# A change to a kernel

A Trainium2 kernel in Tile for eight cores. Each change is traced through the code before it is run; then its result is given, and at the end why.

## The inputs

From the reference program:

~~~python
kernel_name = 'mk_prb_d1_jaxref_r8_5d4ddb'
_drawn_inputs = setup_float32
def setup_float32(seed: int=0):
    np.random.seed(seed)
    _w = jnp.asarray
    def _L0_attn_setup():
        import jax, jax.numpy as jnp
        import numpy as np
        B, S, D = (2, 256, 128)
        H, DH = (16, 64)
        SCALE = DH ** (-0.5)
        key = jax.random.key(0)
        ks = jax.random.split(key, 5)
        def w(k, shape):
            return jax.random.normal(k, shape, dtype=jnp.float32) * 0.02
        return {'x': jax.random.normal(ks[0], (B, S, D), dtype=jnp.float32), 'Wq': w(ks[1], (D, H * DH)), 'Wk': w(ks[2], (D, H * DH)), 'Wv': w(ks[3], (D, H * DH)), 'Wo': w(ks[4], (H * DH, D)), 'bo': jnp.zeros((D,), dtype=jnp.float32)}
    _L0_attn_in = _L0_attn_setup()
    def _L0_ffn_setup():
        import jax, jax.numpy as jnp
        import numpy as np
        B, T, D, E = (4, 128, 128, 8)
        HD = 4 * D
        key = jax.random.key(0)
        k1, k2, k3, k4 = jax.random.split(key, 4)
        std = 0.5 * D ** (-0.5)
        bound = 3.0 ** 0.5 * std
        x = jax.random.normal(k1, (B, T, D), dtype=jnp.float32)
        router_w = jax.random.normal(k2, (E, D), dtype=jnp.float32) * 0.02
        expert_fc = jax.random.uniform(k3, (E, D, HD), dtype=jnp.float32, minval=-bound, maxval=bound)
        expert_proj = jax.random.normal(k4, (E, D, HD), dtype=jnp.float32) * 0.02
        return {'x': x, 'router_w': router_w, 'expert_fc': expert_fc, 'expert_proj': expert_proj}
    _L0_ffn_in = _L0_ffn_setup()
    _d = {'L0_attn_x': _L0_attn_in['x'], 'L0_attn_Wq': _L0_attn_in['Wq'], 'L0_attn_Wk': _L0_attn_in['Wk'], 'L0_attn_Wv': _L0_attn_in['Wv'], 'L0_attn_Wo': _L0_attn_in['Wo'], 'L0_attn_bo': _L0_attn_in['bo'], 'L0_ffn_router_w': _L0_ffn_in['router_w'], 'L0_ffn_expert_fc': _L0_ffn_in['expert_fc'], 'L0_ffn_expert_proj': _L0_ffn_in['expert_proj']}
    _x0 = _d['L0_attn_x']
    _d['L0_attn_x'] = jax.random.normal(jax.random.fold_in(jax.random.key(0), 1), (1, 2048, 128), dtype=_x0.dtype)
    del _x0
    return _d
def setup_float32(seed=0):
    import zlib
    import numpy as np
    out = dict(_drawn_inputs(seed))
    spreads = {'L0_attn_bo': (0.0, 0.316)}
    factors = {'L0_attn_Wq': 8.0, 'L0_attn_Wk': 8.0, 'L0_attn_Wv': 8.0, 'L0_attn_Wo': 8.0}
    for name, (base, spread) in spreads.items():
        noise = np.random.default_rng([zlib.crc32(name.encode()), seed]).standard_normal(out[name].shape)
        drawn = base * np.exp(spread * noise) if base else spread * noise
        out[name] = jnp.asarray(drawn.astype(out[name].dtype))
    for name, factor in factors.items():
        out[name] = (out[name] * factor).astype(out[name].dtype)
    return out
def setup_inputs():
    return {k: jnp.asarray(v).astype(jnp.bfloat16) for k, v in setup_float32(0).items()}
~~~

## The kernel

This version passes the check below.

~~~python
import concourse.bass as bass
from concourse import mybir
from concourse.masks import make_identity
BF = mybir.dt.bfloat16
F32 = mybir.dt.float32
ALU = mybir.AluOpType
ACTF = mybir.ActivationFunctionType
AX = mybir.AxisListType
ENG = mybir.EngineType
CORES = ("core_a", "core_b", "hbm")
GROUP = [list(range(8))]
def input_shard_spec():
    return {
        "L0_attn_x": (None, CORES, None),
        "L0_attn_Wq": (None, CORES),
        "L0_attn_Wk": (None, CORES),
        "L0_attn_Wv": (None, CORES),
        "L0_ffn_expert_proj": (CORES, None, None),
    }
def sync_dep(tc, later, earlier, why):
    tc.add_manual_dep(later.ins, earlier.ins.name,
                      mybir.DependencyInfo(mybir.DependencyClass.Sync, mybir.DependencyReason.DATA), reason=why)
def kernel(tc, ins, outs):
    nc = tc.nc
    out = outs[0]
    x, wq, wk, wv = (ins["L0_attn_" + n] for n in ("x", "Wq", "Wk", "Wv"))
    wo, bo = ins["L0_attn_Wo"], ins["L0_attn_bo"]
    rw, fc, proj = (ins["L0_ffn_" + n] for n in ("router_w", "expert_fc", "expert_proj"))
    with tc.sbuf_pool(name="const", bufs=1) as cp, tc.sbuf_pool(name="work", bufs=2) as wp, \
            tc.sbuf_pool(name="pp", bufs=6) as pp, \
            tc.psum_pool(name="ps", bufs=3) as ps, tc.psum_pool(name="pa", bufs=1) as pa, \
            tc.manual_schedule(engines={ENG.PE, ENG.Activation, ENG.DVE}):
        def C(shape, dt, name):
            return cp.tile(shape, dt, name=name)
        def S(dt=F32):
            return ps.tile([128, 2, 512 if dt == F32 else 1024], dt, name="S", tag="S")
        def gather(dst, src):
            with tc.collective(replica_groups=GROUP, shared_outs=[dst], sems=1) as cc:
                inc = cc.remote_dma_broadcast_einops(dst, src, remote_sem=cc.sems[0], repeat="R p f -> S p R f")
                cc.wait_inc(cc.sems[0], inc, acquire=[dst])
        def alltoall(dst, src):
            with tc.collective(replica_groups=GROUP, shared_outs=[dst], sems=1) as cc:
                inc = cc.remote_dma_broadcast_einops(dst, src, remote_sem=cc.sems[0], rearrange="R p S f -> S p R f")
                cc.wait_inc(cc.sems[0], inc, acquire=[dst])
        xt = [C([128, 128], BF, f"xt{t}") for t in range(2)]
        wk_s, wq_s, wv_s = C([128, 128], BF, "wk_s"), C([128, 128], BF, "wq_s"), C([128, 128], BF, "wv_s")
        nc.sync.dma_start(out=xt[0][:], in_=x[0, 0:128])
        nc.scalar.dma_start(out=xt[1][:], in_=x[0, 128:256])
        nc.sync.dma_start(out=wk_s[:], in_=wk[:, :])
        nc.scalar.dma_start(out=wq_s[:], in_=wq[:, :])
        nc.sync.dma_start(out=wv_s[:], in_=wv[:, :])
        rw_s = C([8, 128], BF, "rw_s")
        nc.sync.dma_start(out=rw_s[:], in_=rw[:, :])
        pj_s = C([128, 512], BF, "pj_s")
        nc.sync.dma_start(out=pj_s[:], in_=proj[0])
        ident = C([128, 128], BF, "ident")
        make_identity(nc, ident[:])
        identf = C([8, 8], F32, "identf")
        make_identity(nc, identf[:])
        iota8 = C([128, 8], F32, "iota8")
        nc.gpsimd.iota(iota8[:], pattern=[[1, 8]], base=0, channel_multiplier=0,
                       allow_small_or_imprecise_dtypes=True)
        v1 = C([128, 16, 2, 65], BF, "v1")
        nc.gpsimd.memset(v1[:, :, :, 64:65], 1.0)
        eps = C([128, 1], F32, "eps")
        nc.vector.memset(eps[:], 1e-5)
        xall = [C([128, 8, 128], BF, f"xall{t}") for t in range(2)]
        pjt = C([128, 8, 512], BF, "pjt")
        kT = C([128, 2048], BF, "kT")
        qT = C([128, 8, 256], BF, "qT")
        otr = [C([128, 8, 128], BF, f"otr{t}") for t in range(2)]
        yall = [C([128, 8, 128], BF, f"yall{t}") for t in range(2)]
        accf = C([128, 2, 128], F32, "accf")
        mask = C([128, 2, 8], F32, "mask")
        xown = C([128, 2, 128], BF, "xown")
        xtp = S(BF)
        sqrts = []
        evac = []
        for t in range(2):
            st = wp.tile([128, 6], F32, name="st")
            mv = wp.tile([128, 2], F32, name="mv")
            nc.vector.bn_stats(out=st[:], in_=xt[t][:])
            nc.vector.bn_aggr(out=mv[:], in_=st[:])
            sd = wp.tile([128, 1], F32, name="sd")
            nc.scalar.activation(sd[:], mv[:, 1:2], ACTF.Sqrt, bias=eps[:])
            rstd = wp.tile([128, 1], F32, name="rstd")
            nc.vector.reciprocal(rstd[:], sd[:])
            xn = wp.tile([128, 128], BF, name="xn")
            nc.vector.tensor_scalar(out=xn[:], in0=xt[t][:], scalar1=mv[:, 0:1], scalar2=rstd[:],
                                    op0=ALU.subtract, op1=ALU.mult)
            nc.tensor.transpose(xtp[:, t, 0:128], xn[:], ident[:])
            evac.append(nc.vector.tensor_copy(xown[:, t], xtp[:, t, 0:128]))
            gather(xall[t][:], xown[:, t])
        warm = wp.tile([128, 1], F32, name="warm")
        nc.scalar.activation(warm[:], eps[:], ACTF.Exp)
        bo_b = C([128, 128], BF, "bo_b")
        wo_s = C([128, 8, 128], BF, "wo_s")
        fc_s = [C([128, 2, 512], BF, f"fc_s{i}") for i in range(4)]
        late = [nc.sync.dma_start(out=fc_s[i][:], in_=fc[2 * i:2 * i + 2].rearrange("e d h -> d e h")) for i in range(4)]
        late.append(nc.sync.dma_start(out=bo_b[:], in_=bo[:].unsqueeze(0).broadcast_to([128, 128])))
        late.append(nc.sync.dma_start(out=wo_s[:], in_=wo.rearrange("(r p) d -> p r d", p=128)))
        for d in late:
            sync_dep(tc, d, evac[1], "the exchange of the tokens goes first on the DMA engines")
        pjp = S(BF)
        for c in range(4):
            nc.tensor.transpose(pjp[:, 0, c * 128:(c + 1) * 128], pj_s[:, c * 128:(c + 1) * 128], ident[:])
        pjo = C([128, 512], BF, "pjo")
        nc.vector.tensor_copy(pjo[:], pjp[:, 0, 0:512])
        gather(pjt[:], pjo[:])
        rsum = wp.tile([8, 1], F32, name="rsum")
        nc.vector.tensor_reduce(out=rsum[:], in_=rw_s[:], axis=AX.X, op=ALU.add)
        nc.vector.tensor_scalar_mul(rsum[:], rsum[:], 1.0 / 128)
        rwc = wp.tile([8, 128], F32, name="rwc")
        nc.vector.tensor_scalar(out=rwc[:], in0=rw_s[:], scalar1=rsum[:], scalar2=None, op0=ALU.subtract)
        rp = S()
        nc.tensor.transpose(rp[:, 0, 0:8], rwc[:], identf[:])
        rwT = C([128, 8], F32, "rwT")
        nc.vector.tensor_copy(rwT[:], rp[:, 0, 0:8])
        xrp = S(BF)
        for t in range(2):
            nc.tensor.transpose(xrp[:, 0, t * 128:(t + 1) * 128], xt[t][:], ident[:])
        xraw = C([128, 256], F32, "xraw")
        nc.vector.tensor_copy(xraw[:], xrp[:, 0, 0:256])
        def routing():
            lg = S()
            for t in range(2):
                nc.tensor.matmul(lg[:, t, 0:8], lhsT=xraw[:, t * 128:(t + 1) * 128], rhs=rwT[:], start=True, stop=True)
            lgs = wp.tile([128, 2, 8], F32, name="lgs")
            nc.vector.tensor_copy(lgs[:], lg[:, :, 0:8])
            mx8 = wp.tile([128, 2, 8], F32, name="mx8")
            ix8 = wp.tile([128, 2, 8], mybir.dt.uint32, name="ix8")
            ixf = wp.tile([128, 2], F32, name="ixf")
            for t in range(2):
                nc.vector.max(out=mx8[:, t], in_=lgs[:, t])
                nc.vector.max_index(out=ix8[:, t], in_max=mx8[:, t], in_values=lgs[:, t])
            nc.vector.tensor_copy(ixf[:], ix8[:, :, 0])
            for t in range(2):
                nc.vector.tensor_scalar(out=mask[:, t], in0=iota8[:], scalar1=ixf[:, t:t + 1], scalar2=None,
                                        op0=ALU.is_equal)
            for t in range(2):
                nc.vector.tensor_tensor(accf[:, t], xt[t][:], bo_b[:], op=ALU.add)
        def q_mm(s, b, o, j):
            nc.tensor.matmul(s[:, b, o:o + 256], lhsT=wq_s[:], rhs=xall[j // 4][:, :, 32 * (j % 4):32 * (j % 4) + 32],
                             start=(o == 0), stop=True, skip_group_check=True)
        def q_block(js):
            s = S()
            for i, j in enumerate(js):
                q_mm(s, i // 2, (i % 2) * 256, j)
            for i, j in enumerate(js):
                nc.vector.tensor_copy(qT[:, j], s[:, i // 2, (i % 2) * 256:(i % 2) * 256 + 256])
        def k_mm(s, b, o, k0, nk):
            t, r = k0 // 8, k0 % 8
            nc.tensor.matmul(s[:, b, o:o + nk * 128], lhsT=wk_s[:],
                             rhs=xall[t][:, r:r + nk].rearrange("p r f -> p (r f)"),
                             start=(o == 0), stop=True, skip_group_check=True)
        def k_copy(s, b, o, k0, nk):
            nc.vector.tensor_copy(kT[:, k0 * 128:(k0 + nk) * 128], s[:, b, o:o + nk * 128])
        def v_block(k0):
            s = S()
            for i in range(8):
                k = k0 + i
                nc.tensor.matmul(s[:, i // 4, (i % 4) * 128:(i % 4) * 128 + 128], lhsT=xall[k // 8][:, k % 8], rhs=wv_s[:],
                                 start=(i % 4 == 0), stop=True, skip_group_check=True)
            for i in range(0, 8, 2):
                nc.vector.tensor_copy(v1[:, k0 + i:k0 + i + 2, :, 0:64],
                                      s[:, i // 4, (i % 4) * 128:(i % 4) * 128 + 256].rearrange("p (k h d) -> p k h d", k=2, h=2))
        sS, pS, accs = {}, {}, {}
        def QK(n):
            j, kk = n // 8, n % 8
            s = sS[n] = S()
            for i in range(2):
                k = kk * 2 + i
                for h in range(2):
                    hs = slice(64 * h, 64 * h + 64)
                    nc.tensor.matmul(s[:, h, i * 256:(i + 1) * 256], lhsT=kT[hs, k * 128:(k + 1) * 128],
                                     rhs=qT[hs, j], start=(i == 0), stop=True, skip_group_check=True)
        def EXP(n):
            p = pS[n] = pp.tile([128, 2, 512], BF, name="p")
            nc.scalar.activation(p[:], sS.pop(n)[:], ACTF.Exp, scale=0.125)
        def PV(n):
            j, kk = n // 8, n % 8
            if kk == 0:
                accs[j] = pa.tile([128, 2, 512], F32, name="acc")
            acc, p = accs[j], pS.pop(n)
            for i in range(2):
                k = kk * 2 + i
                for h in range(2):
                    for u in range(2):
                        for rb in range(2):
                            rs = slice(64 * rb, 64 * rb + 64)
                            c = (h * 2 + u) * 65
                            nc.tensor.matmul(acc[:, rb, c:c + 65],
                                             lhsT=p[rs, h, i * 256 + u * 128:i * 256 + (u + 1) * 128],
                                             rhs=v1[rs, k, h, :],
                                             start=(k == 0 and h == 0 and u == 0), stop=(k == 15),
                                             skip_group_check=True)
        ons = {}
        def normalise(j):
            acc = accs.pop(j)
            half = wp.tile([128, 260], F32, name="half")
            nc.vector.tensor_copy(half[:], acc[:, 0, 0:260])
            osum = wp.tile([128, 4, 65], F32, name="osum")
            nc.vector.tensor_tensor(osum[:].rearrange("p a b -> p (a b)"), acc[:, 1, 0:260], half[:], op=ALU.add)
            rl = wp.tile([128, 4, 1], F32, name="rl")
            nc.vector.reciprocal(rl[:], osum[:, :, 64:65])
            on = ons[j] = wp.tile([128, 2, 2, 64], BF, name="on")
            nc.vector.tensor_tensor(on[:].rearrange("p u h d -> p h u d"),
                                    osum[:, :, 0:64].rearrange("p (h u) d -> p h u d", h=2),
                                    rl[:].rearrange("p (h u) o -> p h u o", h=2).broadcast_to([128, 2, 2, 64]),
                                    op=ALU.mult)
        hqs = {}
        def expert_h(e):
            s = S()
            for c in range(4):
                nc.tensor.matmul(s[:, c // 2, (c % 2) * 256:(c % 2) * 256 + 256],
                                 lhsT=fc_s[e // 2][:, e % 2, c * 128:(c + 1) * 128],
                                 rhs=xown[:].rearrange("p t f -> p (t f)"),
                                 start=(c % 2 == 0), stop=True, skip_group_check=True)
            hr = wp.tile([128, 2, 512], BF, name="hr")
            for b in range(2):
                nc.vector.tensor_scalar_max(hr[:, b], s[:, b], 0.0)
            hq = hqs[e] = wp.tile([128, 4, 256], BF, name="hq")
            nc.gpsimd.tensor_tensor(hq[:].rearrange("p c f -> p (c f)"), hr[:].rearrange("p b f -> p (b f)"),
                                    hr[:].rearrange("p b f -> p (b f)"), op=ALU.mult)
        def finish(j, e):
            s = S()
            if j is not None:
                on = ons.pop(j)
                for u in range(2):
                    nc.tensor.matmul(s[:, 0, u * 128:(u + 1) * 128], lhsT=on[:, u].rearrange("p h d -> p (h d)"),
                                     rhs=ident[:], start=(u == 0), stop=True, skip_group_check=True)
            if e is not None:
                hq = hqs.pop(e)
                for t in range(2):
                    for c in range(4):
                        nc.tensor.matmul(s[:, 1, t * 128:(t + 1) * 128], lhsT=hq[:, c, t * 128:(t + 1) * 128],
                                         rhs=pjt[:, e, c * 128:(c + 1) * 128], start=(t == 0 and c == 0), stop=(c == 3),
                                         skip_group_check=True)
            if j is not None:
                ot = wp.tile([128, 8, 32], BF, name="ot")
                nc.vector.tensor_copy(ot[:].rearrange("p r f -> p (r f)"), s[:, 0, 0:256])
                alltoall(otr[j // 4][:, :, 32 * (j % 4):32 * (j % 4) + 32], ot[:])
            if e is not None:
                for t in range(2):
                    nc.vector.scalar_tensor_tensor(out=accf[:, t], in0=s[:, 1, t * 128:(t + 1) * 128],
                                                   scalar=mask[:, t, e:e + 1], in1=accf[:, t], op0=ALU.mult, op1=ALU.add)
        def output(t):
            s = S()
            for r in range(8):
                nc.tensor.matmul(s[:, 0, 0:128], lhsT=otr[t][:, r], rhs=wo_s[:, r], start=(r == 0), stop=(r == 7))
            y = wp.tile([128, 128], BF, name="y")
            nc.vector.tensor_tensor(y[:], s[:, 0, 0:128], accf[:, t], op=ALU.add)
            gather(yall[t][:], y[:])
            nc.sync.dma_start(out=out[0].rearrange("(r t p) d -> t p r d", t=2, p=128)[t], in_=yall[t][:])
        s = S()
        q_mm(s, 0, 0, 0)
        k_mm(s, 1, 0, 0, 2)
        nc.scalar.copy(qT[:, 0], s[:, 0, 0:256])
        k_copy(s, 1, 0, 0, 2)
        s = S()
        k_mm(s, 0, 0, 2, 4)
        k_mm(s, 1, 0, 6, 2)
        QK(0)
        k_copy(s, 0, 0, 2, 2)
        k_copy(s, 0, 256, 4, 2)
        k_copy(s, 1, 0, 6, 2)
        QK(1)
        def k_half1():
            s = S()
            k_mm(s, 0, 0, 8, 4)
            k_mm(s, 1, 0, 12, 4)
            for i in range(4):
                k_copy(s, i // 2, (i % 2) * 256, 8 + 2 * i, 2)
        events = {0: [lambda: k_half1()], 1: [lambda: v_block(0)], 2: [lambda: v_block(8)],
                  5: [lambda: q_block([1, 2, 3])], 6: [lambda: expert_h(0)], 7: [routing],
                  9: [lambda: q_block([4, 5, 6, 7])]}
        for j in range(8):
            events.setdefault(8 * (j + 1), []).append(lambda j=j: normalise(j))
            events.setdefault(8 * (j + 1) + 2, []).append(lambda j=j: finish(j, j if j < 7 else None))
            if 1 <= j <= 6:
                events.setdefault(8 * j + 5, []).append(lambda j=j: expert_h(j))
        events[8 * 3 + 7] = [lambda: expert_h(7)]
        events[8 * 4 + 6] = [lambda: finish(None, 7)]
        events[8 * 6 + 1] = [lambda: output(0)]
        pv_at = {0: 3, 1: 4, 2: 4, 3: 5, 4: 6, 5: 7, 6: 7}
        for n in range(64 + 3):
            if n + 2 < 64:
                QK(n + 2)
            if n < 64:
                EXP(n)
            for i in range(64):
                if pv_at.get(i, i + 1) == n:
                    PV(i)
            for ev in events.get(n, ()):
                ev()
        output(1)
~~~

## The check

Each version is built for the chip and then run in the instruction-level simulator with its race detector on. The run must end, and the outputs must be finite and agree with the reference within bounds. A version can fail by a data race, a semaphore race, a deadlock, NaN or inf, wrong values, a read of memory that it has not written, or a refusal by the build. The simulator fills memory that was never written with NaN and refuses most reads of bytes that still belong to an earlier tile. Tile gives a tile its slot at its first write; tiles of one tag take their slots in the order in which the code first writes them, while other ready work may be reordered; a deadlock over slots is found when the kernel is built.

## Change 1, to the kernel above

~~~diff
--- before.py
+++ after.py
@@ -27,7 +27,7 @@
     wo, bo = ins["L0_attn_Wo"], ins["L0_attn_bo"]
     rw, fc, proj = (ins["L0_ffn_" + n] for n in ("router_w", "expert_fc", "expert_proj"))
     with tc.sbuf_pool(name="const", bufs=1) as cp, tc.sbuf_pool(name="work", bufs=2) as wp, \
-            tc.sbuf_pool(name="pp", bufs=6) as pp, \
+            tc.sbuf_pool(name="pp", bufs=9) as pp, \
             tc.psum_pool(name="ps", bufs=3) as ps, tc.psum_pool(name="pa", bufs=1) as pa, \
             tc.manual_schedule(engines={ENG.PE, ENG.Activation, ENG.DVE}):
         def C(shape, dt, name):
@@ -74,21 +74,22 @@
         mask = C([128, 2, 8], F32, "mask")
         xown = C([128, 2, 128], BF, "xown")
         xtp = S(BF)
-        sqrts = []
-        evac = []
+        mvs, xns, rst, evac = [], [], [], []
         for t in range(2):
             st = wp.tile([128, 6], F32, name="st")
             mv = wp.tile([128, 2], F32, name="mv")
             nc.vector.bn_stats(out=st[:], in_=xt[t][:])
             nc.vector.bn_aggr(out=mv[:], in_=st[:])
-            sd = wp.tile([128, 1], F32, name="sd")
-            nc.scalar.activation(sd[:], mv[:, 1:2], ACTF.Sqrt, bias=eps[:])
             rstd = wp.tile([128, 1], F32, name="rstd")
-            nc.vector.reciprocal(rstd[:], sd[:])
+            nc.gpsimd.tensor_scalar(out=rstd[:], in0=mv[:, 1:2], scalar1=1e-5, scalar2=-0.5, op0=ALU.add, op1=ALU.pow)
+            mvs.append(mv)
+            rst.append(rstd)
+        for t in range(2):
             xn = wp.tile([128, 128], BF, name="xn")
-            nc.vector.tensor_scalar(out=xn[:], in0=xt[t][:], scalar1=mv[:, 0:1], scalar2=rstd[:],
+            nc.vector.tensor_scalar(out=xn[:], in0=xt[t][:], scalar1=mvs[t][:, 0:1], scalar2=rst[t][:],
                                     op0=ALU.subtract, op1=ALU.mult)
             nc.tensor.transpose(xtp[:, t, 0:128], xn[:], ident[:])
+        for t in range(2):
             evac.append(nc.vector.tensor_copy(xown[:, t], xtp[:, t, 0:128]))
             gather(xall[t][:], xown[:, t])
         warm = wp.tile([128, 1], F32, name="warm")
@@ -139,31 +140,28 @@
                                         op0=ALU.is_equal)
             for t in range(2):
                 nc.vector.tensor_tensor(accf[:, t], xt[t][:], bo_b[:], op=ALU.add)
-        def q_mm(s, b, o, j):
-            nc.tensor.matmul(s[:, b, o:o + 256], lhsT=wq_s[:], rhs=xall[j // 4][:, :, 32 * (j % 4):32 * (j % 4) + 32],
-                             start=(o == 0), stop=True, skip_group_check=True)
-        def q_block(js):
-            s = S()
-            for i, j in enumerate(js):
-                q_mm(s, i // 2, (i % 2) * 256, j)
-            for i, j in enumerate(js):
-                nc.vector.tensor_copy(qT[:, j], s[:, i // 2, (i % 2) * 256:(i % 2) * 256 + 256])
-        def k_mm(s, b, o, k0, nk):
+        acc = pa.tile([128, 2, 512], F32, name="acc")
+        def q_mm(dst, j):
+            nc.tensor.matmul(dst, lhsT=wq_s[:], rhs=xall[j // 4][:, :, 32 * (j % 4):32 * (j % 4) + 32],
+                             start=True, stop=True, skip_group_check=True)
+        def q_pair(j):
+            s = S()
+            q_mm(s[:, 0, 0:256], j)
+            q_mm(s[:, 1, 0:256], j + 1)
+            nc.vector.tensor_copy(qT[:, j:j + 2], s[:, :, 0:256])
+        def k_mm(dst, k0, nk):
             t, r = k0 // 8, k0 % 8
-            nc.tensor.matmul(s[:, b, o:o + nk * 128], lhsT=wk_s[:],
-                             rhs=xall[t][:, r:r + nk].rearrange("p r f -> p (r f)"),
-                             start=(o == 0), stop=True, skip_group_check=True)
-        def k_copy(s, b, o, k0, nk):
-            nc.vector.tensor_copy(kT[:, k0 * 128:(k0 + nk) * 128], s[:, b, o:o + nk * 128])
-        def v_block(k0):
-            s = S()
-            for i in range(8):
+            nc.tensor.matmul(dst, lhsT=wk_s[:], rhs=xall[t][:, r:r + nk].rearrange("p r f -> p (r f)"),
+                             start=True, stop=True, skip_group_check=True)
+        def k_copy(src, k0, nk):
+            nc.vector.tensor_copy(kT[:, k0 * 128:(k0 + nk) * 128], src)
+        def v_four(b, k0):
+            for i in range(4):
                 k = k0 + i
-                nc.tensor.matmul(s[:, i // 4, (i % 4) * 128:(i % 4) * 128 + 128], lhsT=xall[k // 8][:, k % 8], rhs=wv_s[:],
-                                 start=(i % 4 == 0), stop=True, skip_group_check=True)
-            for i in range(0, 8, 2):
-                nc.vector.tensor_copy(v1[:, k0 + i:k0 + i + 2, :, 0:64],
-                                      s[:, i // 4, (i % 4) * 128:(i % 4) * 128 + 256].rearrange("p (k h d) -> p k h d", k=2, h=2))
+                nc.tensor.matmul(acc[:, b, i * 128:(i + 1) * 128], lhsT=xall[k // 8][:, k % 8], rhs=wv_s[:],
+                                 start=(i == 0), stop=True, skip_group_check=True)
+            nc.vector.tensor_copy(v1[:, k0:k0 + 4, :, 0:64],
+                                  acc[:, b].rearrange("p (k h d) -> p k h d", k=4, h=2))
         sS, pS, accs = {}, {}, {}
         def QK(n):
             j, kk = n // 8, n % 8
@@ -179,35 +177,38 @@
             nc.scalar.activation(p[:], sS.pop(n)[:], ACTF.Exp, scale=0.125)
         def PV(n):
             j, kk = n // 8, n % 8
-            if kk == 0:
-                accs[j] = pa.tile([128, 2, 512], F32, name="acc")
-            acc, p = accs[j], pS.pop(n)
+            p = pS.pop(n)
             for i in range(2):
                 k = kk * 2 + i
                 for h in range(2):
                     for u in range(2):
-                        for rb in range(2):
-                            rs = slice(64 * rb, 64 * rb + 64)
-                            c = (h * 2 + u) * 65
-                            nc.tensor.matmul(acc[:, rb, c:c + 65],
+                        c = (h * 2 + u) * 65
+                        for rb in ((None,) if j == 7 else (0, 1)):
+                            rs = slice(0, 128) if rb is None else slice(64 * rb, 64 * rb + 64)
+                            nc.tensor.matmul(acc[:, rb or 0, c:c + 65],
                                              lhsT=p[rs, h, i * 256 + u * 128:i * 256 + (u + 1) * 128],
                                              rhs=v1[rs, k, h, :],
                                              start=(k == 0 and h == 0 and u == 0), stop=(k == 15),
                                              skip_group_check=True)
         ons = {}
         def normalise(j):
-            acc = accs.pop(j)
-            half = wp.tile([128, 260], F32, name="half")
-            nc.vector.tensor_copy(half[:], acc[:, 0, 0:260])
-            osum = wp.tile([128, 4, 65], F32, name="osum")
-            nc.vector.tensor_tensor(osum[:].rearrange("p a b -> p (a b)"), acc[:, 1, 0:260], half[:], op=ALU.add)
+            on = ons[j] = wp.tile([128, 2, 2, 64], BF, name="on")
             rl = wp.tile([128, 4, 1], F32, name="rl")
-            nc.vector.reciprocal(rl[:], osum[:, :, 64:65])
-            on = ons[j] = wp.tile([128, 2, 2, 64], BF, name="on")
-            nc.vector.tensor_tensor(on[:].rearrange("p u h d -> p h u d"),
-                                    osum[:, :, 0:64].rearrange("p (h u) d -> p h u d", h=2),
-                                    rl[:].rearrange("p (h u) o -> p h u o", h=2).broadcast_to([128, 2, 2, 64]),
-                                    op=ALU.mult)
+            if j == 7:
+                src = acc[:, 0, 0:260].rearrange("p (a b) -> p a b", b=65)
+            else:
+                half = wp.tile([128, 260], F32, name="half")
+                nc.vector.tensor_copy(half[:], acc[:, 0, 0:260])
+                osum = wp.tile([128, 4, 65], F32, name="osum")
+                nc.vector.tensor_tensor(osum[:].rearrange("p a b -> p (a b)"), acc[:, 1, 0:260], half[:], op=ALU.add)
+                src = osum[:]
+            nc.vector.reciprocal(rl[:], src[:, :, 64:65])
+            for us in ([slice(0, 1), slice(1, 2)] if j == 7 else [slice(0, 2)]):
+                nu = us.stop - us.start
+                nc.vector.tensor_tensor(on[:, us].rearrange("p u h d -> p h u d"),
+                                        src[:, :, 0:64].rearrange("p (h u) d -> p h u d", h=2)[:, :, us],
+                                        rl[:].rearrange("p (h u) o -> p h u o", h=2)[:, :, us].broadcast_to([128, 2, nu, 64]),
+                                        op=ALU.mult)
         hqs = {}
         def expert_h(e):
             s = S()
@@ -222,67 +223,89 @@
             hq = hqs[e] = wp.tile([128, 4, 256], BF, name="hq")
             nc.gpsimd.tensor_tensor(hq[:].rearrange("p c f -> p (c f)"), hr[:].rearrange("p b f -> p (b f)"),
                                     hr[:].rearrange("p b f -> p (b f)"), op=ALU.mult)
-        def finish(j, e):
-            s = S()
-            if j is not None:
-                on = ons.pop(j)
-                for u in range(2):
-                    nc.tensor.matmul(s[:, 0, u * 128:(u + 1) * 128], lhsT=on[:, u].rearrange("p h d -> p (h d)"),
-                                     rhs=ident[:], start=(u == 0), stop=True, skip_group_check=True)
-            if e is not None:
-                hq = hqs.pop(e)
-                for t in range(2):
-                    for c in range(4):
-                        nc.tensor.matmul(s[:, 1, t * 128:(t + 1) * 128], lhsT=hq[:, c, t * 128:(t + 1) * 128],
-                                         rhs=pjt[:, e, c * 128:(c + 1) * 128], start=(t == 0 and c == 0), stop=(c == 3),
-                                         skip_group_check=True)
-            if j is not None:
-                ot = wp.tile([128, 8, 32], BF, name="ot")
-                nc.vector.tensor_copy(ot[:].rearrange("p r f -> p (r f)"), s[:, 0, 0:256])
-                alltoall(otr[j // 4][:, :, 32 * (j % 4):32 * (j % 4) + 32], ot[:])
-            if e is not None:
-                for t in range(2):
-                    nc.vector.scalar_tensor_tensor(out=accf[:, t], in0=s[:, 1, t * 128:(t + 1) * 128],
-                                                   scalar=mask[:, t, e:e + 1], in1=accf[:, t], op0=ALU.mult, op1=ALU.add)
-        def output(t):
+        def expert_o(e):
+            s = S()
+            hq = hqs.pop(e)
+            for t in range(2):
+                for c in range(4):
+                    nc.tensor.matmul(s[:, t, 0:128], lhsT=hq[:, c, t * 128:(t + 1) * 128],
+                                     rhs=pjt[:, e, c * 128:(c + 1) * 128], start=(c == 0), stop=(c == 3))
+            for t in range(2):
+                nc.vector.scalar_tensor_tensor(out=accf[:, t], in0=s[:, t, 0:128],
+                                               scalar=mask[:, t, e:e + 1], in1=accf[:, t], op0=ALU.mult, op1=ALU.add)
+        def send(j):
+            s = S()
+            on = ons.pop(j)
+            ot = wp.tile([128, 8, 32], BF, name="ot")
+            for u in range(2):
+                nc.tensor.matmul(s[:, u, 0:128], lhsT=on[:, u].rearrange("p h d -> p (h d)"),
+                                 rhs=ident[:], start=True, stop=True)
+            if j == 7:
+                nc.vector.tensor_copy(ot[:, 0:4].rearrange("p r f -> p (r f)"), s[:, 0, 0:128])
+                nc.scalar.copy(ot[:, 4:8].rearrange("p r f -> p (r f)"), s[:, 1, 0:128])
+            else:
+                nc.vector.tensor_copy(ot[:].rearrange("p (u r) f -> p u (r f)", u=2), s[:, :, 0:128])
+            alltoall(otr[j // 4][:, :, 32 * (j % 4):32 * (j % 4) + 32], ot[:])
+        def output(t, lo, hi):
             s = S()
             for r in range(8):
-                nc.tensor.matmul(s[:, 0, 0:128], lhsT=otr[t][:, r], rhs=wo_s[:, r], start=(r == 0), stop=(r == 7))
+                nc.tensor.matmul(s[0:hi, 0, 0:128], lhsT=otr[t][:, r, 0:hi], rhs=wo_s[:, r], start=(r == 0), stop=(r == 7))
             y = wp.tile([128, 128], BF, name="y")
-            nc.vector.tensor_tensor(y[:], s[:, 0, 0:128], accf[:, t], op=ALU.add)
-            gather(yall[t][:], y[:])
-            nc.sync.dma_start(out=out[0].rearrange("(r t p) d -> t p r d", t=2, p=128)[t], in_=yall[t][:])
+            nc.vector.tensor_tensor(y[lo:hi], s[lo:hi, 0, 0:128], accf[lo:hi, t], op=ALU.add)
+            gather(yall[t][lo:hi], y[lo:hi])
+            nc.sync.dma_start(out=out[0].rearrange("(r t p) d -> t p r d", t=2, p=128)[t, lo:hi], in_=yall[t][lo:hi])
         s = S()
-        q_mm(s, 0, 0, 0)
-        k_mm(s, 1, 0, 0, 2)
+        q_mm(s[:, 0, 0:256], 0)
+        k_mm(s[:, 1, 0:256], 0, 2)
         nc.scalar.copy(qT[:, 0], s[:, 0, 0:256])
-        k_copy(s, 1, 0, 0, 2)
-        s = S()
-        k_mm(s, 0, 0, 2, 4)
-        k_mm(s, 1, 0, 6, 2)
+        k_copy(s[:, 1, 0:256], 0, 2)
+        k_mm(acc[:, 0], 2, 4)
+        k_mm(acc[:, 1, 0:256], 6, 2)
         QK(0)
-        k_copy(s, 0, 0, 2, 2)
-        k_copy(s, 0, 256, 4, 2)
-        k_copy(s, 1, 0, 6, 2)
+        k_copy(acc[:, 0, 0:256], 2, 2)
         QK(1)
-        def k_half1():
-            s = S()
-            k_mm(s, 0, 0, 8, 4)
-            k_mm(s, 1, 0, 12, 4)
-            for i in range(4):
-                k_copy(s, i // 2, (i % 2) * 256, 8 + 2 * i, 2)
-        events = {0: [lambda: k_half1()], 1: [lambda: v_block(0)], 2: [lambda: v_block(8)],
-                  5: [lambda: q_block([1, 2, 3])], 6: [lambda: expert_h(0)], 7: [routing],
-                  9: [lambda: q_block([4, 5, 6, 7])]}
+        k_copy(acc[:, 0, 256:512], 4, 2)
+        k_copy(acc[:, 1, 0:256], 6, 2)
+        def k_four(b, k0):
+            k_mm(acc[:, b], k0, 4)
+            k_copy(acc[:, b], k0, 4)
+        def q_one(b, j):
+            q_mm(acc[:, b, 0:256], j)
+            nc.vector.tensor_copy(qT[:, j], acc[:, b, 0:256])
+        events = {}
+        def at(n, f, *a):
+            events.setdefault(n, []).append(lambda: f(*a))
+        at(0, k_four, 0, 8)
+        at(1, k_four, 1, 12)
+        at(1, v_four, 0, 0)
+        at(2, v_four, 1, 4)
+        at(2, v_four, 0, 8)
+        at(3, v_four, 1, 12)
+        at(3, q_one, 0, 1)
+        at(8, routing)
+        busy = {8}
         for j in range(8):
-            events.setdefault(8 * (j + 1), []).append(lambda j=j: normalise(j))
-            events.setdefault(8 * (j + 1) + 2, []).append(lambda j=j: finish(j, j if j < 7 else None))
-            if 1 <= j <= 6:
-                events.setdefault(8 * j + 5, []).append(lambda j=j: expert_h(j))
-        events[8 * 3 + 7] = [lambda: expert_h(7)]
-        events[8 * 4 + 6] = [lambda: finish(None, 7)]
-        events[8 * 6 + 1] = [lambda: output(0)]
-        pv_at = {0: 3, 1: 4, 2: 4, 3: 5, 4: 6, 5: 7, 6: 7}
+            at(8 * j + 8, normalise, j)
+            at(8 * j + 10, send, j)
+            busy |= {8 * j + 8, 8 * j + 10}
+        for n, j in ((12, 2), (28, 4), (44, 6)):
+            at(n, q_pair, j)
+            busy.add(n)
+        n = 13
+        for e in range(8):
+            while n in busy:
+                n += 1
+            at(n, expert_h, e)
+            busy.add(n)
+            m = n + 3
+            while m in busy:
+                m += 1
+            at(m, expert_o, e)
+            busy.add(m)
+            n += 5
+        at(max(k for k in busy if k < 57) + 1, output, 0, 0, 128)
+        at(62, output, 1, 0, 96)
+        pv_at = {0: 5, 1: 5, 2: 6, 3: 6, 4: 7, 5: 7, 6: 8, 7: 8}
         for n in range(64 + 3):
             if n + 2 < 64:
                 QK(n + 2)
@@ -293,4 +316,4 @@
                     PV(i)
             for ev in events.get(n, ()):
                 ev()
-        output(1)
+        output(1, 96, 128)
~~~

### Trace

1. The diff in order.
 - `pp` goes from 6 to 9 buffers of 2 KiB.
 - The Sqrt and reciprocal become `nc.gpsimd.tensor_scalar(... add, pow)`. `mv` and `rstd` are kept in lists, and the loop is split in three.
 - `acc` becomes one persistent two-bank PSUM tile. The K, V and one Q projection go through it.
 - `PV` uses all 128 rows in bank 0 for j == 7, and `normalise(7)` reads that bank alone.
 - `finish` is split into `expert_o` and `send`, one product per bank. `send(7)` copies on two engines.
 - `output` takes a row range.
 - The start-up code, the event table and `pv_at` are rewritten.

2. The rstd hunk. GpSimd reads `mv[:, 1:2]` and writes `rstd`. Both are SBUF fp32, so its lack of a PSUM path does not matter. The value is (var + 1e-5)^-0.5, as before. Do two `mv` tiles outlive their slots? Tag `mv` has `bufs=2` and exactly two tiles are made, as for `rstd` and `xn`. The transposes for t = 0 and 1 write `xtp[:, t, 0:128]`. A row of 1024 bf16 is 2 KiB, so each has its own bank. `evac` still has two entries for `evac[1]`, and `eps` is still written and read by `warm`. Whether the builder accepts `pow` here is not settled by a printed line; nothing printed forbids it.

3. PSUM space. `S` has 3 × 2 banks and `acc` has 2, making 8 of 8 as before. `pp` grows by 6 KiB; the constants are roughly 45 KiB and the working tiles are small, far below the 208 KiB usable.

4. Start-up through `acc`. `k_mm(acc[:, 0], 2, 4)` writes 512 columns, one bank; `k_mm(acc[:, 1, 0:256], 6, 2)` writes the other. Three DVE copies empty them. QK(0) needs k 0 and 1, copied from `s`. QK(1) needs k 2 and 3, whose copy is written just before it. QK(2) at n=0 needs 4 and 5, and QK(3) at n=1 needs 6 and 7; both are copied. QK(4) at n=2 needs 8 and 9, from `at(0, k_four, 0, 8)`. QK(6) at n=4 needs 12 and 13, from `at(1, k_four, 1, 12)`. Each new matmul into a bank follows the copy out of it in code, and Tile orders accesses within one tile.

5. `v_four`. Does only `start=(i == 0)` leave the other columns accumulating on old K values? The Trainium skill's PSUM page says the first matmul clears the bits of the whole bank over the written quadrants, and a later one overwrites where the bit is clear. Columns 128 to 511 therefore overwrite. The copy maps 512 columns as (4, 2, 64) into `v1[:, k0:k0 + 4, :, 0:64]`, with matching shapes. All 16 k are done at n=3. `q_one(0, 1)` then uses bank 0 and fills `qT[:, 1]` before QK(8) at n=6.

6. `PV` timing against `acc`. PV(0) and PV(1) run at n=5, after the last projection at n=3. PV(6) and PV(7) run at n=8, before that step's events, which contain `normalise(0)`. PV(8) runs at n=9. In the middle, PV(31) runs at 32 and `normalise(3)` at 32; PV(32) follows at 33. At the end PV(63) runs at 64 with `normalise(7)`. A group's first `start` therefore always follows the previous readout.

7. Live `p` tiles. At n=5, EXP(5) precedes PV(0): six are live. At n=6, tiles 2 to 6 are live before the PVs, at n=7 tiles 4 to 7, and at n=8 tiles 6 to 8. Nine slots cannot jam.

8. Bank rules in `PV`. For j < 7, rows 0–63 write bank 0 and rows 64–127 bank 1. Row tiles sharing a bank would collide by the PSUM page, but these do not share. For j == 7, `rb or 0` gives bank 0 with a 128-row operand; contraction over both halves needs no second partial. Bank 1 then holds old j=6 data: does anything read it? `normalise(7)` takes `acc[:, 0, 0:260]` only. Its column index (h*2+u)*65 agrees with the `(h u)` split, and the u slices have width 1 on output, input and `rl` alike. One PSUM input per VectorE instruction holds.

9. Slots of `S`. After EXP(n), tiles n+1 and n+2 are live, leaving one slot for an event. The event's readers are written before QK(n+3). At n=8 only `routing` takes an `S`. The scheduling loop gives `expert_h` at 13, 19, 25, 30, 35, 41, 46, 51 and `expert_o` at 17, 22, 29, 33, 38, 45, 49, 54. None coincide with a `send` or `q_pair`. `output(0)` lands at 57. Each PE wait for an `S` slot is thus on ACT or DVE work earlier in order, with no cycle.

10. Q pairs: 12, 28 and 44 precede QK(16) at 14, QK(32) at 30 and QK(48) at 46. `s[:, :, 0:256]` matches `qT[:, j:j + 2]`. `mask` and `accf` come from n=8, before the first `expert_o` at 17; the last update at 54 precedes every `output`. Each `hq` is consumed before the next is made.

11. `send`. Transposes go to two banks, each `start=True`. `ot` split as `(u r)` gives 4 × 32 = 128 per u, matching both copies. For j=7 DVE reads bank 0 and ScalarE bank 1, so the two banks differ. Does the `alltoall` miss one writer? Both write the same `ot` tile, which Tile tracks.

12. Split output. `output(1, 0, 96)` at 62 follows `send(6)` at 58 and reads `otr[1][:, r, 0:96]`, the columns of j = 4, 5, 6. A fast peer's `send(7)` writes columns 96 to 127, disjoint. The product goes to `s[0:96]`. The final call computes 128 rows and uses 96 to 127; start partition 96 is a quadrant edge, and all three operands start there. The gathers fill disjoint partitions of `yall[1]`, each followed by its own output DMA of the same rows. The closures use `at`'s own parameters, so late binding does no harm.

13. Nothing found leads to a failure. The riskiest new access is `otr[1][:, r, 0:96]` beside the last incoming exchange; its index range and the `acquire=[dst]` of the three earlier exchanges close it. Residual doubt lies in the GpSimd `pow` and the partition-sliced gather. The forecast is a pass.

Verdict before the run: it passes the check (chance of passing: 77 in 100).

### Result

The version was refused by the build.

~~~text
AssertionError: tensor_scalar on nc.gpsimd: op0=add and op1=pow must each be one of bypass, add, subtract, mult, max, min, is_equal, is_gt, is_ge, is_le, is_lt, the Pool engine's TENSOR_SCALAR op set (neuron-cc: NCC_IXCG966 "Instruction engine check failed (Pool)"; a bit-vector op pair is a Vector-engine-only form there, NCC_IBIR766). not_equal and the bit-vector ops run on nc.vector.tensor_scalar; divide, pow, mod and abs_max on neither engine's tensor_scalar
~~~

## Trying a fix

The build refuses an instruction by its operation pair: `tensor_scalar on nc.gpsimd: op0=add and op1=pow`. The message's list for the Pool engine contains add but not pow, and it adds that pow runs on neither engine's tensor_scalar, so moving the call to `nc.vector` cannot help. The change brought in exactly one such call, the `rstd` line with `scalar2=-0.5`, in the first loop over t. Step 2 left its legality open. The other direct `nc.gpsimd` compute calls are the iota, the memset and multiplying `tensor_tensor` calls; no other `pow` is printed. A repair has to supply (variance + 1e-5)^-0.5 from accepted operations. The passing kernel did so with a Sqrt activation biased by `eps`, then a VectorE reciprocal. Restoring that pair in place leaves the split loops, lists and persistent `acc` intact.

~~~diff
--- before.py
+++ after.py
@@ -82,5 +82,7 @@
             nc.vector.bn_aggr(out=mv[:], in_=st[:])
             rstd = wp.tile([128, 1], F32, name="rstd")
-            nc.gpsimd.tensor_scalar(out=rstd[:], in0=mv[:, 1:2], scalar1=1e-5, scalar2=-0.5, op0=ALU.add, op1=ALU.pow)
+            sd = wp.tile([128, 1], F32, name="sd")
+            nc.scalar.activation(sd[:], mv[:, 1:2], ACTF.Sqrt, bias=eps[:])
+            nc.vector.reciprocal(rstd[:], sd[:])
             mvs.append(mv)
             rst.append(rstd)
~~~

The refused instruction is gone, and both replacements were accepted in the earlier passing kernel. `eps` is written before the loop. Tag `sd` makes two tiles for two slots of four bytes per partition, so neither space nor slots jam. Each reciprocal waits only for a Sqrt whose input is already written. What remains is a second fault hidden by this early refusal, chiefly in the partition-sliced final gather or the persistent `acc`; the traced accesses give no definite one, so a pass is likelier. Chance of passing: 77 in 100.

The patched version passed the check.

The run confirms that the build accepts the patched version and that the check passes; it was not run on a chip. The patch cures the fault for the check. It gives up moving the root off ScalarE, and the first `reciprocal` again stands before the second `bn_stats` in VectorE's order. Keeping `sd` in a list and taking both reciprocals in the second loop would put both `bn_stats` before the first `reciprocal` again; no run tested it. The try gave each `sd` slot four bytes per partition; that is the size of the tile, and its slot is padded to 32 bytes, which still fits easily.

## Why change 1 failed

The rule is one of instruction form: each op of a `tensor_scalar` must be in the op set of the engine that issues it. The rule comes from the build's own assertion, which names the ops and the engine and nothing about the operands' shape or memory. Before the change the root was a ScalarE activation followed by a VectorE reciprocal, so these lines never met it.

On a chip. The build refuses this version, so no program exists and nothing reaches a chip.

The trace in hindsight. Step 2 went wrong. It visited the right line and raised the right question, whether the builder accepts `pow` there, but closed it with "nothing printed forbids it". It tested memory access and the value, then went on as if the op were legal for that engine's `tensor_scalar`. Step 13 named "the GpSimd `pow`" again as residual doubt, yet called `otr[1][:, r, 0:96]` the riskiest new access.

The printed code gave a warning, though not the rule. The kernel before the change uses `pow` nowhere, and its only elementwise GpSimd arithmetic in printed lines is the `mult` in `nc.gpsimd.tensor_tensor`. An op new to the kernel, on an instruction new to that engine, was the least supported line in the diff.

No second fault showed. The patched version leaves the lines traced in steps 3 to 12 as the change wrote them, and it passed, which agrees with those steps finding no failure there.

To carry over. When a change moves arithmetic to another engine, check every op of the instruction against the op set of that engine's form of it; per the message, `pow` is in neither the Pool nor the Vector `tensor_scalar` set.
